# A change to a kernel

A Trainium2 kernel in Tile for eight cores. Each change is traced through the code before it is run; then its result is given, and at the end why.

## The inputs

From the reference program:

~~~python
kernel_name = 'mk_adj_preln_d2_adj_r2_fe60d5'
~~~

The reference program's inputs, by name, type and shape, before any split over the cores:

~~~text
x: bfloat16 [64, 128, 128]
adj: bfloat16 [128, 128]
L0_gnn_W: bfloat16 [128, 384]
L1_gnn_Wg0: bfloat16 [128, 128]
L1_gnn_bg0: bfloat16 [128]
L1_gnn_Wg1: bfloat16 [128, 128]
L1_gnn_bg1: bfloat16 [128]
L1_gnn_Wih: bfloat16 [4, 512, 128]
L1_gnn_Whh: bfloat16 [4, 512, 128]
L1_gnn_bih: bfloat16 [4, 512]
L1_gnn_bhh: bfloat16 [4, 512]
~~~

## The kernel

This version passes the check below.

~~~python
import numpy as np
import ml_dtypes
from contextlib import ExitStack
from concourse import bass, mybir
F32 = mybir.dt.float32
BF16 = mybir.dt.bfloat16
ACT = mybir.ActivationFunctionType
ALU = mybir.AluOpType
AX = mybir.AxisListType
ET = mybir.EngineType
NG = 4
GB = 2
NT = GB * 128
HEADS = 4
HD = 32
NEG = -1.0e30
EPS = 1e-5
ORDER = (1, 0, 3, 2)
LAT = {("PE", "ACT"): .2, ("PE", "DVE"): .2, ("PE", "PE"): 0.0, ("DVE", "DVE"): .13,
       ("ACT", "ACT"): .15, ("POOL", "POOL"): .12}
BIAS = (4.5, 3.0, 1.5, 0.0)
EPS_T = 0.05
PEN = {"PE": 0.0, "ACT": 0.1, "DVE": 0.0, "POOL": 0.0}
class Plan:
    def __init__(self):
        self.ops = []
        self.lastw = {}
        self.readers = {}
    def op(self, engs, reads, writes, fn, g=None, at=0.0, name="", pri=None):
        i = len(self.ops)
        preds = set()
        for r in reads:
            if r in self.lastw:
                preds.add(self.lastw[r])
        for w in writes:
            if w in self.lastw:
                preds.add(self.lastw[w])
            preds.update(self.readers.get(w, ()))
        preds.discard(i)
        for r in reads:
            self.readers.setdefault(r, set()).add(i)
        for w in writes:
            self.lastw[w] = i
            self.readers[w] = set()
        self.ops.append(dict(engs=engs, preds=preds, fn=fn, g=g, at=at, name=name, pri=pri))
        return i
    def schedule(self):
        ops = self.ops
        n = len(ops)
        succ = [[] for _ in range(n)]
        for i, o in enumerate(ops):
            for p in o["preds"]:
                succ[p].append(i)
        rank = [0.0] * n
        for i in range(n - 1, -1, -1):
            d = min(ops[i]["engs"].values())
            rank[i] = d + max((rank[s] + .17 for s in succ[i]), default=0.0)
        pri = [o["pri"] if o["pri"] is not None else rank[i] + (BIAS[o["g"]] if o["g"] is not None else 0.0)
               for i, o in enumerate(ops)]
        left = [len(o["preds"]) for o in ops]
        ready = [i for i in range(n) if not left[i]]
        free, done, eng, order = {}, [0.0] * n, [None] * n, []
        while ready:
            cand = []
            for i in ready:
                best = None
                for e, d in ops[i]["engs"].items():
                    st = max(free.get(e, 0.0), ops[i]["at"])
                    for p in ops[i]["preds"]:
                        st = max(st, done[p] + LAT.get((eng[p], e), .17))
                    if best is None or st + d + PEN[e] < best[3]:
                        best = (st + d, st, e, st + d + PEN[e])
                cand.append((best[1], best[2], best[0], i))
            t0, e0 = min(cand)[:2]
            _, i, st, fin = max((pri[i], i, st, fin) for st, e, fin, i in cand if e == e0 and st <= t0 + EPS_T)
            done[i], eng[i] = fin, e0
            free[e0] = fin
            order.append((st, len(order), i, e0))
            ready.remove(i)
            for s in succ[i]:
                left[s] -= 1
                if not left[s]:
                    ready.append(s)
        order.sort()
        self.makespan = max(done)
        return [(i, e, st) for st, _, i, e in order]
def input_shard_spec():
    return {"x": (("core_a", "core_b", "hbm"), None, None)}
def _consts():
    ident = np.eye(128, dtype=np.float32)
    sel = np.zeros((128, 4), np.float32)
    for k in range(8):
        sel[k, ORDER.index(k % 4)] = 1.0
    sel = np.repeat(sel[:, :, None], 128, axis=2)
    nsel = np.zeros((128, HEADS, 128), np.float32)
    for k in range(HEADS):
        nsel[k, k, :] = -1.0
    perm = np.zeros((128, GB, 4, 64), np.float32)
    for b in range(GB):
        for t in range(128):
            perm[t, b, t % 4, b * 32 + t // 4] = 1.0
    return ident, np.concatenate([nsel.reshape(128, -1), sel.reshape(128, -1), perm.reshape(128, -1), np.zeros((128, 64), np.float32)],
                                 axis=1)
def kernel(tc, ins, outs):
    nc = tc.nc
    out = outs[0]
    bf = ml_dtypes.bfloat16
    id_np, c_np = _consts()
    id_d = nc.inline_tensor(id_np.astype(bf), name="c_id")
    c_d = nc.inline_tensor(c_np.astype(bf), name="c_cst")
    outv = out.rearrange("(r g b) (t q) d -> g (b t) r (q d)", r=8, g=NG, q=4)
    P = Plan()
    ENG = {"PE": nc.tensor, "ACT": nc.scalar, "DVE": nc.vector, "POOL": nc.gpsimd}
    mm = nc.tensor.matmul
    def act_ps(n):
        return n / 1200 + .051
    def act_sb(n):
        return n / 1200 + .093
    def dve(n, rate=1):
        return n / (960 * rate) + .066
    def pe(n):
        return n / 1950
    with ExitStack() as es:
        cst = es.enter_context(tc.sbuf_pool(name="cst", bufs=1))
        psM = es.enter_context(tc.psum_pool(name="psM", bufs=1))
        def ctile(shape, dt, name):
            return cst.tile(shape, dt, name=name)
        x_sb = [ctile([128, GB, 128], BF16, f"x{g}") for g in range(NG)]
        ident = ctile([128, 128], BF16, "ident")
        cc_sb = ctile([128, 1600], BF16, "cc_sb")
        adj = ctile([128, 128], BF16, "adj")
        adjT = ctile([128, 128], BF16, "adjT")
        w = ctile([128, 384], BF16, "w")
        wg = ctile([128, 2, 128], BF16, "wg")
        bgr = ctile([128, 2, 128], BF16, "bgr")
        wihT = ctile([128, 4, 512], BF16, "wihT")
        whhT = ctile([128, 3, 512], BF16, "whhT")
        b8 = ctile([128, 4, 128], BF16, "b8")
        mhalf = ctile([128, GB], F32, "mhalf")
        mask = ctile([128, 128], BF16, "mask")
        maskT = ctile([128, 128], BF16, "maskT")
        zsrc = ctile([128, 512], BF16, "zsrc")
        nsel = cc_sb[:, 0:512].rearrange("p (a b) -> p a b", a=4)
        sel = cc_sb[:, 512:1024].rearrange("p (a b) -> p a b", a=4)
        def pm(b, q):
            c0 = 1024 + (b * 4 + q) * 64
            return cc_sb[:, c0:c0 + 128]
        kz = [ctile([128, HEADS, GB, 128], BF16, f"kz{g}") for g in range(NG)]
        mx = [[ctile([128, 128], BF16, f"mx{g}{b}") for b in range(GB)] for g in range(NG)]
        Hw = [ctile([128, 2 * NT], BF16, f"Hw{g}") for g in range(NG)]
        v1 = [ctile([128, GB, HEADS, HD + 1], BF16, f"v1{g}") for g in range(NG)]
        evAll = [ctile([64, NG, 8, n], BF16, f"ev{n}") for n in (384, 128)]
        evA, evB = [[t[:, g] for g in range(NG)] for t in evAll]
        def rep(ap2, n):
            return ap2.unsqueeze(1).to_broadcast([ap2.shape[0], n, ap2.shape[1]])
        def flat(ap):
            return ap.rearrange("p a b -> p (a b)")
        nc.scalar.preload_act_table(ACT.Exp)
        xin = ins["x"]
        def ldx(g, eng):
            eng.dma_start(out=x_sb[g][:], in_=xin[g * GB:(g + 1) * GB].rearrange("b t d -> t b d"))
        nc.gpsimd.memset(zsrc[:].bitcast(F32), 0.0)
        nc.gpsimd.memset(mhalf[:], -0.5)
        nc.gpsimd.memset(b8[:].rearrange("p a b -> p (a b)").bitcast(F32), 0.0)
        ldx(0, nc.sync)
        nc.scalar.dma_start(out=ident[:], in_=id_d[:, :])
        nc.sync.dma_start(out=w[:], in_=ins["L0_gnn_W"][:, :])
        nc.scalar.dma_start(out=adj[:], in_=ins["adj"][:, :])
        ldx(1, nc.sync)
        ldx(2, nc.sync)
        ldx(3, nc.sync)
        nc.sync.dma_start_transpose(out=adjT[:], in_=ins["adj"][:, :])
        nc.sync.dma_start(out=cc_sb[:], in_=c_d[:, :])
        nc.sync.dma_start(out=wg[:, 0, :], in_=ins["L1_gnn_Wg0"][:, :])
        nc.sync.dma_start(out=bgr[:, 0, :], in_=ins["L1_gnn_bg0"][:].partition_broadcast(128))
        nc.sync.dma_start(out=wg[:, 1, :], in_=ins["L1_gnn_Wg1"][:, :])
        nc.sync.dma_start(out=bgr[:, 1, :], in_=ins["L1_gnn_bg1"][:].partition_broadcast(128))
        nc.sync.dma_start(out=b8[0:4], in_=ins["L1_gnn_bih"][:, :].rearrange("p (g k) -> g p k", g=4))
        nc.sync.dma_start(out=b8[4:8], in_=ins["L1_gnn_bhh"][:, :].rearrange("p (g k) -> g p k", g=4))
        for p in range(4):
            nc.sync.dma_start_transpose(out=wihT[:, p, :], in_=ins["L1_gnn_Wih"][p])
            if p:
                nc.sync.dma_start_transpose(out=whhT[:, p - 1, :], in_=ins["L1_gnn_Whh"][p])
        EXPS = [f"exp{g}{b}" for g in range(NG) for b in range(GB)]
        T_X = (2.5, 3.6, 4.0, 4.4)
        def wx(p, slot):
            q = ORDER[slot]
            return wihT[:, p, q * 128:(q + 1) * 128]
        def wh(p, slot):
            q = ORDER[slot]
            return whhT[:, p - 1, q * 128:(q + 1) * 128]
        for g in range(NG):
            P.op({"POOL": .56, "DVE": .55}, [], [f"kz{g}"],
                 lambda e, g=g: ENG[e].memset(kz[g][:].rearrange("p a b c -> p (a b c)").bitcast(F32), 0.0), g=g)
            for b in range(GB):
                P.op({"POOL": .1}, [], [f"m{g}{b}"],
                     lambda e, g=g, b=b: ENG[e].memset(mx[g][b][:].bitcast(F32), 0.0), g=g)
            P.op({"POOL": .16}, [], [f"Hpad{g}"],
                 lambda e, g=g: ENG[e].memset(Hw[g][:, NT:].bitcast(F32), 0.0), g=g, at=4.0 + g)
            P.op({"POOL": .08}, [], [f"v1{g}"],
                 lambda e, g=g: ENG[e].memset(v1[g][:, :, :, HD:HD + 1], 1.0), g=g)
        P.op({"DVE": .13}, [], ["mask"],
             lambda e: nc.vector.tensor_scalar(mask[:], adj[:], 0.0, NEG, ALU.is_equal, ALU.mult), at=3.4, g=0)
        P.op({"DVE": .13}, [], ["maskT"],
             lambda e: nc.vector.tensor_scalar(maskT[:], adjT[:], 0.0, NEG, ALU.is_equal, ALU.mult), at=5.5, g=0)
        wb = {}
        def warm(k):
            if not wb:
                wb["t"] = psM.tile([128, 512], F32, tag=f"ps{NG - 1}1", name="warm")
            for _ in range(k):
                mm(wb["t"][:], zsrc[:, 0:128], zsrc[:], start=True, stop=True)
        P.op({"PE": .3 + .427 * 9}, [], [f"ps{NG - 1}1"], lambda e: warm(9))
        for _ in range(7):
            P.op({"PE": .263}, [], [f"ps{NG - 1}1"], lambda e: warm(1), pri=-10.0)
        def evac(g, dst_key, dst, src_key, src, n, relu=False, half=False, name=""):
            def fn(e):
                if e == "ACT":
                    nc.scalar.activation(dst(), src(), ACT.Relu if relu else ACT.Copy)
                elif relu:
                    nc.vector.tensor_scalar_max(dst(), src(), 0.0)
                else:
                    nc.vector.tensor_copy(dst(), src())
            P.op({"ACT": act_ps(n), "DVE": dve(n, 2 if half else 1)}, [src_key], [dst_key], fn, g=g, name=name)
        def lnorm(g, src, skey, dst, dkey, nm, at=0.0):
            st = ctile([128, GB, 6], F32, f"{nm}st{g}")
            mv = ctile([128, GB, 2], F32, f"{nm}mv{g}")
            rs = ctile([128, GB], F32, f"{nm}rs{g}")
            ve = ctile([128, GB], F32, f"{nm}ve{g}")
            for b in range(GB):
                P.op({"DVE": .2}, [skey], [f"{nm}st{g}{b}"],
                     lambda e, b=b: nc.vector.bn_stats(st[:, b, :], src[:, b, :]), g=g, at=at)
            for b in range(GB):
                P.op({"DVE": .08}, [f"{nm}st{g}{b}"], [f"{nm}mv{g}{b}"],
                     lambda e, b=b: nc.vector.bn_aggr(mv[:, b, :], st[:, b, :]), g=g)
            P.op({"DVE": .07, "POOL": .11}, [f"{nm}mv{g}{b}" for b in range(GB)], [f"{nm}ve{g}"],
                 lambda e: ENG[e].tensor_scalar_add(ve[:], mv[:, :, 1], EPS), g=g)
            P.op({"POOL": .67}, [f"{nm}ve{g}"], [f"{nm}rs{g}"],
                 lambda e: nc.gpsimd.tensor_tensor(rs[:], ve[:], mhalf[:], ALU.pow), g=g)
            P.op({"DVE": .07}, [f"{nm}rs{g}"], [f"{nm}nm{g}", f"{nm}ve{g}"],
                 lambda e: nc.vector.scalar_tensor_tensor(ve[:], mv[:, :, 0], -1.0, rs[:], ALU.mult, ALU.mult), g=g)
            for b in range(GB):
                def f(e, b=b):
                    if e == "ACT":
                        nc.scalar.activation(dst[:, b, :], src[:, b, :], ACT.Relu, bias=ve[:, b:b + 1],
                                             scale=rs[:, b:b + 1])
                    else:
                        ENG[e].tensor_scalar(dst[:, b, :], src[:, b, :], rs[:, b:b + 1], ve[:, b:b + 1],
                                             ALU.mult, ALU.add)
                        if nm == "b":
                            ENG[e].tensor_scalar_max(dst[:, b, :], dst[:, b, :], 0.0)
                opt = {"ACT": .386, "DVE": .223, "POOL": .77} if nm == "a" else {"ACT": .386, "DVE": .45}
                P.op(opt, [f"{nm}nm{g}", skey], [f"{dkey}{b}"], f, g=g)
        def bank(g, j):
            return f"ps{g}{j}"
        def newps(g, j, box, shape, dt=F32):
            box["t"] = psM.tile(shape, dt, tag=bank(g, j), name=f"q{g}{j}")
            return box["t"]
        def front(g):
            xg = x_sb[g]
            A, B = bank(g, 0), bank(g, 1)
            xn = ctile([128, GB, 128], BF16, f"xn{g}")
            lnorm(g, xg, f"x{g}", xn, f"xn{g}", "a", at=T_X[g])
            bx1 = {}
            hT = ctile([128, GB, 128], BF16, f"hT{g}")
            def f(e):
                t = newps(g, 0, bx1, [128, GB, 128], BF16)
                for b in range(GB):
                    nc.tensor.transpose(t[:, b, :], xn[:, b, :], ident[:])
            P.op({"PE": 2 * pe(128)}, [f"xn{g}{b}" for b in range(GB)], [A], f, g=g)
            evac(g, f"hT{g}", lambda: hT[:], A, lambda: bx1["t"][:], 256, relu=True, half=True)
            bx2 = {}
            qk = ctile([128, 2, GB, 128], BF16, f"qk{g}")
            def f(e):
                t = newps(g, 1, bx2, [128, 2, GB, 128])
                mm(t[:, 0], w[:, 0:128], hT[:], start=True, stop=False, skip_group_check=True)
                mm(t[:, 1], w[:, 128:256], hT[:], start=False, stop=True, skip_group_check=True)
            P.op({"PE": 2 * pe(256)}, [f"hT{g}"], [B], f, g=g)
            evac(g, f"qk{g}", lambda: qk[:], B, lambda: bx2["t"][:], 512)
            for h in range(HEADS):
                r = slice(32 * h, 32 * h + 32)
                P.op({"DVE": .135, "POOL": .34}, [f"qk{g}", f"kz{g}"], [f"kz{g}{h}"],
                     lambda e, r=r, h=h: ENG[e].tensor_copy(kz[g][r, h], qk[r, 1]), g=g)
            bx3 = {}
            def f(e):
                t = newps(g, 0, bx3, [128, GB, 128])
                for b in range(GB):
                    mm(t[:, b, :], hT[:, b, :], w[:, 256:384], start=True, stop=True)
            P.op({"PE": pe(256)}, [f"hT{g}"], [A], f, g=g)
            evac(g, f"v1{g}", lambda: v1[g][:, :, :, 0:HD], A,
                 lambda: bx3["t"][:].rearrange("p b (h d) -> p b h d", h=HEADS), 256)
            kzs = [f"kz{g}{h}" for h in range(HEADS)]
            mT = [ctile([128, 128], BF16, f"mT{g}{b}") for b in range(GB)]
            eT = ctile([128, GB, HEADS, 128], BF16, f"eT{g}")
            for b in range(GB):
                bk = bank(g, b)
                bs, bm, bt = {}, {}, {}
                def f(e, b=b, bs=bs):
                    t = newps(g, b, bs, [128, HEADS, 128])
                    mm(t[:], ident[:], rep(mask[:], HEADS), start=True, stop=False)
                    mm(t[:], qk[:, 0, b, :], kz[g][:, :, b, :], start=False, stop=True)
                P.op({"PE": 2 * pe(512)}, ["mask", f"qk{g}"] + kzs, [bk], f, g=g)
                P.op({"DVE": .602}, [bk], [f"m{g}{b}"],
                     lambda e, b=b, bs=bs: nc.vector.tensor_reduce(mx[g][b][:, 0:HEADS], bs["t"][:], AX.X, ALU.max), g=g)
                def f(e, b=b, bm=bm):
                    t = newps(g, b, bm, [128, 128], BF16)
                    nc.tensor.transpose(t[:], mx[g][b][:], ident[:])
                P.op({"PE": pe(128)}, [f"m{g}{b}"], [bk], f, g=g)
                def f(e, b=b, bm=bm):
                    if e == "ACT":
                        nc.scalar.copy(mT[b][:], bm["t"][:])
                    else:
                        nc.vector.tensor_copy(mT[b][:], bm["t"][:])
                P.op({"DVE": .135, "ACT": .158}, [bk], [f"mT{g}{b}"], f, g=g)
                def f(e, b=b, bt=bt):
                    t = newps(g, b, bt, [128, HEADS, 128])
                    mm(t[:], ident[:], rep(maskT[:], HEADS), start=True, stop=False, skip_group_check=True)
                    for h in range(HEADS):
                        mm(t[:, h, :], kz[g][:, h, b, :], qk[:, 0, b, :], start=False, stop=False,
                           skip_group_check=True)
                P.op({"PE": pe(512) + 4 * pe(128)}, ["maskT", f"qk{g}"] + kzs, [bk], f, g=g)
                def f(e, b=b, bt=bt):
                    for h in range(HEADS):
                        mm(bt["t"][:, h, :], nsel[:, h, :], mT[b][:], start=False, stop=True,
                           skip_group_check=True)
                P.op({"PE": 4 * pe(128)}, [f"mT{g}{b}"], [bk], f, g=g, at=7.0)
                P.op({"ACT": act_ps(512)}, [bk], [f"eT{g}{b}", f"exp{g}{b}"],
                     lambda e, b=b, bt=bt: nc.scalar.activation(eT[:, b], bt["t"][:], ACT.Exp,
                                                                scale=float(1.0 / np.sqrt(HD))), g=g)
            x2 = ctile([128, GB, 128], BF16, f"x2{g}")
            at = ctile([128, GB, HEADS, HD], BF16, f"at{g}")
            rd = ctile([128, GB, HEADS, 1], F32, f"rd{g}")
            for b in range(GB):
                bk = bank(g, b)
                bo = {}
                def f(e, b=b, bo=bo):
                    t = newps(g, b, bo, [128, HEADS, HD + 1])
                    for h in range(HEADS):
                        mm(t[:, h, :], eT[:, b, h, :], v1[g][:, b, h, :], start=True, stop=True)
                P.op({"PE": 4 * pe(33)}, [f"eT{g}{b}", f"v1{g}"], [bk], f, g=g)
                P.op({"DVE": .08}, [bk], [f"rd{g}{b}"],
                     lambda e, b=b, bo=bo: nc.vector.reciprocal(rd[:, b], bo["t"][:, :, HD:HD + 1]), g=g)
                P.op({"DVE": dve(128)}, [bk, f"rd{g}{b}"], [f"at{g}{b}"],
                     lambda e, b=b, bo=bo: nc.vector.tensor_tensor(
                         at[:, b], bo["t"][:, :, 0:HD], rd[:, b].to_broadcast([128, HEADS, HD]), ALU.mult), g=g)
            P.op({"DVE": dve(256, 2), "POOL": .62}, [f"at{g}{b}" for b in range(GB)], [f"x2{g}"],
                 lambda e: ENG[e].tensor_tensor(x2[:], at[:].rearrange("p b h d -> p b (h d)"), xg[:], ALU.add), g=g)
            h2 = ctile([128, GB, 128], BF16, f"h2{g}")
            lnorm(g, x2, f"x2{g}", h2, f"h2{g}", "b")
            bu = {}
            uT = ctile([128, GB, 128], BF16, f"uT{g}")
            def f(e):
                t = newps(g, 0, bu, [128, GB, 128])
                for b in range(GB):
                    mm(t[:, b, :], h2[:, b, :], adjT[:], start=True, stop=True)
            P.op({"PE": pe(256)}, [f"h2{g}{b}" for b in range(GB)], [A], f, g=g)
            evac(g, f"uT{g}", lambda: uT[:], A, lambda: bu["t"][:], 256)
            bz = {}
            z1 = ctile([128, GB, 128], BF16, f"z1{g}")
            def f(e):
                t = newps(g, 1, bz, [128, GB, 128])
                mm(t[:], bgr[:, 0, :], rep(adjT[:], GB), start=True, stop=False)
            P.op({"PE": pe(256)}, [], [B], f, g=g)
            P.op({"PE": pe(256)}, [f"uT{g}"], [B],
                 lambda e: mm(bz["t"][:], wg[:, 0, :], uT[:], start=False, stop=True), g=g)
            evac(g, f"z1{g}", lambda: z1[:], B, lambda: bz["t"][:], 256, relu=True)
            by = {}
            y2 = ctile([128, GB, 128], BF16, f"y2{g}")
            def f(e):
                t = newps(g, 0, by, [128, GB, 128])
                for b in range(GB):
                    mm(t[:, b, :], z1[:, b, :], wg[:, 1, :], start=True, stop=True)
            P.op({"PE": pe(256)}, [f"z1{g}"], [A], f, g=g)
            evac(g, f"y2{g}", lambda: y2[:], A, lambda: by["t"][:], 256)
            b2 = {}
            gt = ctile([128, GB, 128], BF16, f"gt{g}")
            def f(e):
                t = newps(g, 1, b2, [128, GB, 128])
                mm(t[:], bgr[:, 1, :], rep(adjT[:], GB), start=True, stop=False)
            P.op({"PE": pe(256)}, [], [B], f, g=g)
            def f(e):
                for b in range(GB):
                    mm(b2["t"][:, b, :], y2[:, b, :], adjT[:], start=False, stop=(b == GB - 1))
            P.op({"PE": pe(256)}, [f"y2{g}"], [B], f, g=g)
            evac(g, f"gt{g}", lambda: gt[:], B, lambda: b2["t"][:], 256, relu=True)
            return x2, gt
        def act(g, func, dst, src, reads, writes, dur, scale=1.0):
            P.op({"ACT": dur}, reads, writes, lambda e: nc.scalar.activation(dst(), src(), func, scale=scale), g=g)
        def tt(g, dst, a, b, op, reads, writes, n):
            P.op({"DVE": dve(n, 2)}, reads, writes, lambda e: nc.vector.tensor_tensor(dst(), a(), b(), op), g=g)
        def lstm(g, x2, gt):
            A, B = bank(g, 0), bank(g, 1)
            H = Hw[g][:, 0:NT].rearrange("h (b t) -> h b t", b=GB)
            def Hq(q):
                return Hw[g][:, q:2 * NT:4]
            ba, bb = {}, {}
            def f(e):
                t = newps(g, 0, ba, [128, 2, GB, 128])
                mm(t[:], b8[:, 0, :], sel[:, 1:3, :].unsqueeze(2).to_broadcast([128, 2, GB, 128]),
                   start=True, stop=False, skip_group_check=True)
            P.op({"PE": pe(512)}, [], [A], f, g=g)
            def f(e):
                t = newps(g, 1, bb, [128, GB, 128])
                mm(t[:], b8[:, 0, :], rep(sel[:, 3, :], GB), start=True, stop=False, skip_group_check=True)
                mm(t[:], wx(0, 3), gt[:], start=False, stop=True, skip_group_check=True)
            P.op({"PE": 2 * pe(256)}, [f"gt{g}"], [B], f, g=g)
            def f(e):
                for s in (1, 2):
                    mm(ba["t"][:, s - 1], wx(0, s), gt[:], start=False, stop=True, skip_group_check=True)
            P.op({"PE": 2 * pe(256)}, [f"gt{g}"], [A], f, g=g)
            s1 = ctile([128, 4, NT], BF16, f"s1{g}")
            tc1 = ctile([128, NT], BF16, f"tc1{g}")
            k = f"p1{g}"
            act(g, ACT.Tanh, lambda: s1[:, 2], lambda: flat(bb["t"][:]), [B], [k + "g"], act_ps(256))
            act(g, ACT.Sigmoid, lambda: s1[:, 0:2], lambda: ba["t"][:].rearrange("p s a b -> p s (a b)"), [A] + EXPS,
                [k + "io"], act_ps(512))
            tt(g, lambda: s1[:, 3], lambda: s1[:, 0], lambda: s1[:, 2], ALU.mult, [k + "g", k + "io"], [k + "c"], 256)
            act(g, ACT.Tanh, lambda: tc1[:], lambda: s1[:, 3], [k + "c"], [k + "t"], act_sb(256))
            tt(g, lambda: Hw[g][:, 0:NT], lambda: s1[:, 1], lambda: tc1[:], ALU.mult, [k + "t", k + "io"], [f"H{g}"], 256)
            ths = [ctile([128, 5 * 128], BF16, f"th{g}{i}") for i in range(2)]
            abt = ctile([128, 256], BF16, f"ab{g}")
            tct = [ctile([128, 128], BF16, f"tc{g}{i}") for i in range(2)]
            hnt = [ctile([128, 128], BF16, f"hn{g}{i}") for i in range(2)]
            step = 0
            for p in range(2, 5):
                if p == 4:
                    bA = {}
                    oa = ctile([64, 384], BF16, f"oa{g}")
                    cA = (step + 1) % 2
                    def f(e):
                        t = newps(g, cA, bA, [128, 3, 128])
                        for q in range(3):
                            for b in range(GB):
                                mm(t[:, q, :], pm(b, q), x2[:, b, :], start=(q == 0 and b == 0), stop=False,
                                   skip_group_check=True)
                        for q in range(3):
                            mm(t[:, q, :], Hq(q), ident[:], start=False, stop=True, skip_group_check=True)
                    P.op({"PE": 9 * pe(128)}, [f"x2{g}", f"H{g}"], [bank(g, cA)], f, g=g)
                    evac(g, f"oa{g}", lambda: oa[:], bank(g, cA), lambda: flat(bA["t"][0:64]), 384)
                    send(g, f"oa{g}", oa, evA[g], 0, outv[g][:, :, 0:384])
                nw = 128 // p
                N = GB * nw
                hkey = hprev = None
                for j in range(p):
                    s0 = 1 if j == 0 else 0
                    ci, ni = step % 2, (step + 1) % 2
                    th = ths[ci][:, 0:5 * N].rearrange("p (a b) -> p a b", a=5)
                    thn = ths[ni][:, 0:5 * N].rearrange("p (a b) -> p a b", a=5)
                    ab = abt[:, 0:2 * N].rearrange("p (a b) -> p a b", a=2)
                    tcv, hn = tct[ci][:, 0:N], hnt[ci][:, 0:N]
                    bk = bank(g, ci)
                    K = f"th{g}{ci}"
                    KN = f"th{g}{ni}"
                    xs = H[:, :, 0:nw * p].rearrange("h b (k p) -> h b k p", p=p)[:, :, :, j]
                    bx = {}
                    def f(e, bx=bx, ci=ci, p=p, s0=s0, N=N):
                        t = newps(g, ci, bx, [128, 4, N])
                        mm(t[:, s0:4, :], b8[:, p - 1, :], sel[:, s0:4, 0:N], start=True, stop=False,
                           skip_group_check=True)
                    P.op({"PE": pe((4 - s0) * N)}, [], [bk], f, g=g)
                    def f(e, bx=bx, p=p, s0=s0, xs=xs):
                        for s in range(s0, 4):
                            mm(bx["t"][:, s, :].rearrange("p (a b) -> p a b", a=GB), wx(p - 1, s), xs, start=False,
                               stop=True, skip_group_check=True)
                    P.op({"PE": pe((4 - s0) * N)}, [f"H{g}"], [bk], f, g=g)
                    if j:
                        def f(e, bx=bx, p=p, hprev=hprev):
                            for s in (3, 0, 1, 2):
                                mm(bx["t"][:, s, :], wh(p - 1, s), hprev, start=False, stop=True,
                                   skip_group_check=True)
                        P.op({"PE": pe(4 * N)}, [hkey], [bk], f, g=g)
                    act(g, ACT.Sigmoid, lambda th=th, s0=s0: th[:, s0:3], lambda bx=bx, s0=s0: bx["t"][:, s0:3],
                        [bk], [K + "s"], act_ps((3 - s0) * N))
                    act(g, ACT.Tanh, lambda th=th: th[:, 4], lambda bx=bx: bx["t"][:, 3], [bk], [K + "g"], act_ps(N))
                    if j == 0:
                        tt(g, lambda thn=thn: thn[:, 3], lambda th=th: th[:, 1], lambda th=th: th[:, 4], ALU.mult,
                           [K + "s", K + "g"], [KN + "c"], N)
                    else:
                        tt(g, lambda ab=ab: ab, lambda th=th: th[:, 0:2], lambda th=th: th[:, 3:5], ALU.mult,
                           [K + "s", K + "g", K + "c"], [f"ab{g}"], 2 * N)
                        tt(g, lambda thn=thn: thn[:, 3], lambda ab=ab: ab[:, 0], lambda ab=ab: ab[:, 1], ALU.add,
                           [f"ab{g}"], [KN + "c"], N)
                    act(g, ACT.Tanh, lambda tcv=tcv: tcv, lambda thn=thn: thn[:, 3], [KN + "c"], [f"tc{g}{ci}"],
                        act_sb(N))
                    if j < p - 1:
                        tt(g, lambda hn=hn: hn, lambda th=th: th[:, 2], lambda tcv=tcv: tcv, ALU.mult,
                           [K + "s", f"tc{g}{ci}"], [f"hn{g}{ci}"], N)
                        hprev, hkey = hn, f"hn{g}{ci}"
                    else:
                        def v2(ap):
                            return ap.rearrange("p (a b) -> p a b", a=GB)
                        tt(g, lambda xs=xs: xs, lambda th=th: v2(th[:, 2]), lambda tcv=tcv: v2(tcv), ALU.mult,
                           [K + "s", f"tc{g}{ci}"], [f"H{g}"], N)
                    step += 1
            bp = {}
            c = step % 2
            bk = bank(g, c)
            ob = ctile([64, 128], BF16, f"ob{g}")
            def f(e):
                t = newps(g, c, bp, [128, 128])
                for b in range(GB):
                    mm(t[:], pm(b, 3), x2[:, b, :], start=(b == 0), stop=False)
            P.op({"PE": 2 * pe(128)}, [f"x2{g}"], [bk], f, g=g)
            P.op({"PE": pe(128)}, [f"H{g}"], [bk],
                 lambda e: mm(bp["t"][:], Hq(3), ident[:], start=False, stop=True), g=g)
            evac(g, f"ob{g}", lambda: ob[:], bk, lambda: bp["t"][0:64], 128)
            send(g, f"ob{g}", ob, evB[g], 1, outv[g][:, :, 384:512])
        def send(g, key, src, dst, k, view):
            def f(e):
                cc = coll["cc"]
                sem = cc.sems[2 * g + k]
                inc = cc.remote_dma_broadcast_einops(dst, src[:], remote_sem=sem, repeat="R p f -> S p R f")
                cc.wait_inc(sem, inc, acquire=[dst])
                nc.sync.dma_start(out=view, in_=dst)
            P.op({"POOL": .6}, [key, "coll"], [], f, g=g)
        coll = {}
        def opencoll(e):
            for t in evAll:
                nc.gpsimd.tensor_copy(t[0:1, :, 0, 0:1], whhT[0:1, 2, 0:NG].unsqueeze(2))
            coll["cc"] = es.enter_context(tc.collective(
                replica_groups=[list(range(8))], shared_outs=[t[:] for t in evAll], sems=2 * NG))
        fr = [front(g) for g in range(NG)]
        P.op({"POOL": .3}, [], ["coll"], opencoll, at=20.0)
        for g in range(NG):
            lstm(g, *fr[g])
        sched = P.schedule()
        with tc.manual_schedule(engines={ET.PE, ET.Activation, ET.DVE, ET.Pool}):
            for i, e, _ in sched:
                P.ops[i]["fn"](e)
~~~

## The check

Each version is built for the chip and then run in the instruction-level simulator with its race detector on. The run must end, and the outputs must be finite and agree with the reference within bounds. A version can fail by a data race, a semaphore race, a deadlock, NaN or inf, wrong values, a read of memory that it has not written, or a refusal by the build. The simulator fills memory that was never written with NaN and refuses most reads of bytes that still belong to an earlier tile. Tile gives a tile its slot at its first write; tiles of one tag take their slots in the order in which the code first writes them, while other ready work may be reordered; a deadlock over slots is found when the kernel is built. The race detector takes semaphore waits and drains, with what follows from them, as order. Queue order serves between TensorE's matmuls and transposes, except in the row-tile case below; on another engine it does not order a compute instruction's write after an earlier compute instruction's read, whatever the distance. It also counts as data races, when nothing orders them, two engines on one PSUM bank and 32-partition quadrant, reads included; two matmuls from different row tiles of one tiling mode into one bank and quadrant; and two Pool instructions in which different Q7 cores both read or both write the same 16 partitions, the cores being counted from each operand's start partition. A wait on an engine's compute instruction covers its earlier compute instructions. Most reads of SBUF or PSUM bytes last written under another tensor's name are refused, padding included.

## Change 1, to the kernel above

~~~diff
--- before.py
+++ after.py
@@ -17,10 +17,10 @@
 EPS = 1e-5
 ORDER = (1, 0, 3, 2)
 LAT = {("PE", "ACT"): .2, ("PE", "DVE"): .2, ("PE", "PE"): 0.0, ("DVE", "DVE"): .13,
-       ("ACT", "ACT"): .15, ("POOL", "POOL"): .12}
+       ("ACT", "ACT"): .15, ("POOL", "POOL"): .12, ("POOL", "DMA"): .35, ("DMA", "SP"): .32, ("SP", "DMA"): .65}
 BIAS = (4.5, 3.0, 1.5, 0.0)
 EPS_T = 0.05
-PEN = {"PE": 0.0, "ACT": 0.1, "DVE": 0.0, "POOL": 0.0}
+PEN = {"PE": 0.0, "ACT": 0.1, "DVE": 0.0, "POOL": 0.0, "DMA": 0.0, "SP": 0.0}
 class Plan:
     def __init__(self):
         self.ops = []
@@ -92,14 +92,11 @@
     for k in range(8):
         sel[k, ORDER.index(k % 4)] = 1.0
     sel = np.repeat(sel[:, :, None], 128, axis=2)
-    nsel = np.zeros((128, HEADS, 128), np.float32)
-    for k in range(HEADS):
-        nsel[k, k, :] = -1.0
     perm = np.zeros((128, GB, 4, 64), np.float32)
     for b in range(GB):
         for t in range(128):
             perm[t, b, t % 4, b * 32 + t // 4] = 1.0
-    return ident, np.concatenate([nsel.reshape(128, -1), sel.reshape(128, -1), perm.reshape(128, -1), np.zeros((128, 64), np.float32)],
+    return ident, np.concatenate([sel.reshape(128, -1), perm.reshape(128, -1), np.zeros((128, 64), np.float32)],
                                  axis=1)
 def kernel(tc, ins, outs):
     nc = tc.nc
@@ -127,7 +124,7 @@
             return cst.tile(shape, dt, name=name)
         x_sb = [ctile([128, GB, 128], BF16, f"x{g}") for g in range(NG)]
         ident = ctile([128, 128], BF16, "ident")
-        cc_sb = ctile([128, 1600], BF16, "cc_sb")
+        cc_sb = ctile([128, 1088], BF16, "cc_sb")
         adj = ctile([128, 128], BF16, "adj")
         adjT = ctile([128, 128], BF16, "adjT")
         w = ctile([128, 384], BF16, "w")
@@ -140,13 +137,11 @@
         mask = ctile([128, 128], BF16, "mask")
         maskT = ctile([128, 128], BF16, "maskT")
         zsrc = ctile([128, 512], BF16, "zsrc")
-        nsel = cc_sb[:, 0:512].rearrange("p (a b) -> p a b", a=4)
-        sel = cc_sb[:, 512:1024].rearrange("p (a b) -> p a b", a=4)
+        sel = cc_sb[:, 0:512].rearrange("p (a b) -> p a b", a=4)
         def pm(b, q):
-            c0 = 1024 + (b * 4 + q) * 64
+            c0 = 512 + (b * 4 + q) * 64
             return cc_sb[:, c0:c0 + 128]
         kz = [ctile([128, HEADS, GB, 128], BF16, f"kz{g}") for g in range(NG)]
-        mx = [[ctile([128, 128], BF16, f"mx{g}{b}") for b in range(GB)] for g in range(NG)]
         Hw = [ctile([128, 2 * NT], BF16, f"Hw{g}") for g in range(NG)]
         v1 = [ctile([128, GB, HEADS, HD + 1], BF16, f"v1{g}") for g in range(NG)]
         evAll = [ctile([64, NG, 8, n], BF16, f"ev{n}") for n in (384, 128)]
@@ -192,9 +187,6 @@
         for g in range(NG):
             P.op({"POOL": .56, "DVE": .55}, [], [f"kz{g}"],
                  lambda e, g=g: ENG[e].memset(kz[g][:].rearrange("p a b c -> p (a b c)").bitcast(F32), 0.0), g=g)
-            for b in range(GB):
-                P.op({"POOL": .1}, [], [f"m{g}{b}"],
-                     lambda e, g=g, b=b: ENG[e].memset(mx[g][b][:].bitcast(F32), 0.0), g=g)
             P.op({"POOL": .16}, [], [f"Hpad{g}"],
                  lambda e, g=g: ENG[e].memset(Hw[g][:, NT:].bitcast(F32), 0.0), g=g, at=4.0 + g)
             P.op({"POOL": .08}, [], [f"v1{g}"],
@@ -271,46 +263,36 @@
             bx2 = {}
             qk = ctile([128, 2, GB, 128], BF16, f"qk{g}")
             def f(e):
-                t = newps(g, 1, bx2, [128, 2, GB, 128])
+                t = newps(g, 1, bx2, [128, 2, GB, 128], BF16)
                 mm(t[:, 0], w[:, 0:128], hT[:], start=True, stop=False, skip_group_check=True)
                 mm(t[:, 1], w[:, 128:256], hT[:], start=False, stop=True, skip_group_check=True)
             P.op({"PE": 2 * pe(256)}, [f"hT{g}"], [B], f, g=g)
-            evac(g, f"qk{g}", lambda: qk[:], B, lambda: bx2["t"][:], 512)
+            evac(g, f"qk{g}", lambda: qk[:], B, lambda: bx2["t"][:], 512, half=True)
             for h in range(HEADS):
                 r = slice(32 * h, 32 * h + 32)
                 P.op({"DVE": .135, "POOL": .34}, [f"qk{g}", f"kz{g}"], [f"kz{g}{h}"],
                      lambda e, r=r, h=h: ENG[e].tensor_copy(kz[g][r, h], qk[r, 1]), g=g)
             bx3 = {}
             def f(e):
-                t = newps(g, 0, bx3, [128, GB, 128])
+                t = newps(g, 0, bx3, [128, GB, 128], BF16)
                 for b in range(GB):
                     mm(t[:, b, :], hT[:, b, :], w[:, 256:384], start=True, stop=True)
             P.op({"PE": pe(256)}, [f"hT{g}"], [A], f, g=g)
             evac(g, f"v1{g}", lambda: v1[g][:, :, :, 0:HD], A,
-                 lambda: bx3["t"][:].rearrange("p b (h d) -> p b h d", h=HEADS), 256)
+                 lambda: bx3["t"][:].rearrange("p b (h d) -> p b h d", h=HEADS), 256, half=True)
             kzs = [f"kz{g}{h}" for h in range(HEADS)]
-            mT = [ctile([128, 128], BF16, f"mT{g}{b}") for b in range(GB)]
+            mn = ctile([128, GB, HEADS], BF16, f"mn{g}")
             eT = ctile([128, GB, HEADS, 128], BF16, f"eT{g}")
             for b in range(GB):
                 bk = bank(g, b)
-                bs, bm, bt = {}, {}, {}
+                bs, bt = {}, {}
                 def f(e, b=b, bs=bs):
                     t = newps(g, b, bs, [128, HEADS, 128])
                     mm(t[:], ident[:], rep(mask[:], HEADS), start=True, stop=False)
                     mm(t[:], qk[:, 0, b, :], kz[g][:, :, b, :], start=False, stop=True)
                 P.op({"PE": 2 * pe(512)}, ["mask", f"qk{g}"] + kzs, [bk], f, g=g)
                 P.op({"DVE": .602}, [bk], [f"m{g}{b}"],
-                     lambda e, b=b, bs=bs: nc.vector.tensor_reduce(mx[g][b][:, 0:HEADS], bs["t"][:], AX.X, ALU.max), g=g)
-                def f(e, b=b, bm=bm):
-                    t = newps(g, b, bm, [128, 128], BF16)
-                    nc.tensor.transpose(t[:], mx[g][b][:], ident[:])
-                P.op({"PE": pe(128)}, [f"m{g}{b}"], [bk], f, g=g)
-                def f(e, b=b, bm=bm):
-                    if e == "ACT":
-                        nc.scalar.copy(mT[b][:], bm["t"][:])
-                    else:
-                        nc.vector.tensor_copy(mT[b][:], bm["t"][:])
-                P.op({"DVE": .135, "ACT": .158}, [bk], [f"mT{g}{b}"], f, g=g)
+                     lambda e, b=b, bs=bs: nc.vector.tensor_reduce(mn[:, b, :], bs["t"][:], AX.X, ALU.max, negate=True), g=g)
                 def f(e, b=b, bt=bt):
                     t = newps(g, b, bt, [128, HEADS, 128])
                     mm(t[:], ident[:], rep(maskT[:], HEADS), start=True, stop=False, skip_group_check=True)
@@ -320,15 +302,14 @@
                 P.op({"PE": pe(512) + 4 * pe(128)}, ["maskT", f"qk{g}"] + kzs, [bk], f, g=g)
                 def f(e, b=b, bt=bt):
                     for h in range(HEADS):
-                        mm(bt["t"][:, h, :], nsel[:, h, :], mT[b][:], start=False, stop=True,
+                        mm(bt["t"][:, h, :], mn[:, b, h:h + 1].to_broadcast([128, 128]), ident[:], start=False, stop=True,
                            skip_group_check=True)
-                P.op({"PE": 4 * pe(128)}, [f"mT{g}{b}"], [bk], f, g=g, at=7.0)
+                P.op({"PE": 4 * pe(128)}, [f"m{g}{b}"], [bk], f, g=g)
                 P.op({"ACT": act_ps(512)}, [bk], [f"eT{g}{b}", f"exp{g}{b}"],
                      lambda e, b=b, bt=bt: nc.scalar.activation(eT[:, b], bt["t"][:], ACT.Exp,
                                                                 scale=float(1.0 / np.sqrt(HD))), g=g)
             x2 = ctile([128, GB, 128], BF16, f"x2{g}")
             at = ctile([128, GB, HEADS, HD], BF16, f"at{g}")
-            rd = ctile([128, GB, HEADS, 1], F32, f"rd{g}")
             for b in range(GB):
                 bk = bank(g, b)
                 bo = {}
@@ -337,11 +318,10 @@
                     for h in range(HEADS):
                         mm(t[:, h, :], eT[:, b, h, :], v1[g][:, b, h, :], start=True, stop=True)
                 P.op({"PE": 4 * pe(33)}, [f"eT{g}{b}", f"v1{g}"], [bk], f, g=g)
-                P.op({"DVE": .08}, [bk], [f"rd{g}{b}"],
-                     lambda e, b=b, bo=bo: nc.vector.reciprocal(rd[:, b], bo["t"][:, :, HD:HD + 1]), g=g)
-                P.op({"DVE": dve(128)}, [bk, f"rd{g}{b}"], [f"at{g}{b}"],
+                P.op({"DVE": dve(128)}, [bk], [f"at{g}{b}"],
                      lambda e, b=b, bo=bo: nc.vector.tensor_tensor(
-                         at[:, b], bo["t"][:, :, 0:HD], rd[:, b].to_broadcast([128, HEADS, HD]), ALU.mult), g=g)
+                         at[:, b], bo["t"][:, :, 0:HD], bo["t"][:, :, HD:HD + 1].to_broadcast([128, HEADS, HD]),
+                         ALU.divide), g=g)
             P.op({"DVE": dve(256, 2), "POOL": .62}, [f"at{g}{b}" for b in range(GB)], [f"x2{g}"],
                  lambda e: ENG[e].tensor_tensor(x2[:], at[:].rearrange("p b h d -> p b (h d)"), xg[:], ALU.add), g=g)
             h2 = ctile([128, GB, 128], BF16, f"h2{g}")
@@ -349,11 +329,11 @@
             bu = {}
             uT = ctile([128, GB, 128], BF16, f"uT{g}")
             def f(e):
-                t = newps(g, 0, bu, [128, GB, 128])
+                t = newps(g, 0, bu, [128, GB, 128], BF16)
                 for b in range(GB):
                     mm(t[:, b, :], h2[:, b, :], adjT[:], start=True, stop=True)
             P.op({"PE": pe(256)}, [f"h2{g}{b}" for b in range(GB)], [A], f, g=g)
-            evac(g, f"uT{g}", lambda: uT[:], A, lambda: bu["t"][:], 256)
+            evac(g, f"uT{g}", lambda: uT[:], A, lambda: bu["t"][:], 256, half=True)
             bz = {}
             z1 = ctile([128, GB, 128], BF16, f"z1{g}")
             def f(e):
@@ -366,11 +346,11 @@
             by = {}
             y2 = ctile([128, GB, 128], BF16, f"y2{g}")
             def f(e):
-                t = newps(g, 0, by, [128, GB, 128])
+                t = newps(g, 0, by, [128, GB, 128], BF16)
                 for b in range(GB):
                     mm(t[:, b, :], z1[:, b, :], wg[:, 1, :], start=True, stop=True)
             P.op({"PE": pe(256)}, [f"z1{g}"], [A], f, g=g)
-            evac(g, f"y2{g}", lambda: y2[:], A, lambda: by["t"][:], 256)
+            evac(g, f"y2{g}", lambda: y2[:], A, lambda: by["t"][:], 256, half=True)
             b2 = {}
             gt = ctile([128, GB, 128], BF16, f"gt{g}")
             def f(e):
@@ -411,7 +391,7 @@
             tc1 = ctile([128, NT], BF16, f"tc1{g}")
             k = f"p1{g}"
             act(g, ACT.Tanh, lambda: s1[:, 2], lambda: flat(bb["t"][:]), [B], [k + "g"], act_ps(256))
-            act(g, ACT.Sigmoid, lambda: s1[:, 0:2], lambda: ba["t"][:].rearrange("p s a b -> p s (a b)"), [A] + EXPS,
+            act(g, ACT.Sigmoid, lambda: s1[:, 0:2], lambda: ba["t"][:].rearrange("p s a b -> p s (a b)"), [A, "sig"],
                 [k + "io"], act_ps(512))
             tt(g, lambda: s1[:, 3], lambda: s1[:, 0], lambda: s1[:, 2], ALU.mult, [k + "g", k + "io"], [k + "c"], 256)
             act(g, ACT.Tanh, lambda: tc1[:], lambda: s1[:, 3], [k + "c"], [k + "t"], act_sb(256))
@@ -511,7 +491,10 @@
                 inc = cc.remote_dma_broadcast_einops(dst, src[:], remote_sem=sem, repeat="R p f -> S p R f")
                 cc.wait_inc(sem, inc, acquire=[dst])
                 nc.sync.dma_start(out=view, in_=dst)
-            P.op({"POOL": .6}, [key, "coll"], [], f, g=g)
+            P.op({"POOL": .1}, [key, "coll"], [f"snt{g}{k}"], f, g=g)
+            P.op({"DMA": (1.09, .364)[k]}, [f"snt{g}{k}"], [f"rcv{g}{k}"], None, g=g)
+            P.op({"SP": .55}, [f"rcv{g}{k}"], [f"iss{g}{k}"], None, g=g)
+            P.op({"DMA": (1.16, .73)[k]}, [f"iss{g}{k}"], [f"out{g}{k}"], None, g=g)
         coll = {}
         def opencoll(e):
             for t in evAll:
@@ -520,9 +503,11 @@
                 replica_groups=[list(range(8))], shared_outs=[t[:] for t in evAll], sems=2 * NG))
         fr = [front(g) for g in range(NG)]
         P.op({"POOL": .3}, [], ["coll"], opencoll, at=20.0)
+        P.op({"ACT": 1.29}, EXPS, ["sig"], lambda e: nc.scalar.preload_act_table(ACT.Sigmoid))
         for g in range(NG):
             lstm(g, *fr[g])
         sched = P.schedule()
         with tc.manual_schedule(engines={ET.PE, ET.Activation, ET.DVE, ET.Pool}):
             for i, e, _ in sched:
-                P.ops[i]["fn"](e)
+                if P.ops[i]["fn"]:
+                    P.ops[i]["fn"](e)
~~~

### Trace

1. Hunks in order.
 - `LAT` and `PEN` gain `"DMA"` and `"SP"` entries (host-side numbers only).
 - `_consts` drops `nsel`; `cc_sb` shrinks from 1600 to 1088 columns, `sel` moves to 0:512, and `pm` uses base 512.
 - `mx` and its Pool memsets go.
 - `qk`, `v1`, `uT` and `y2` PSUM tiles (tags `ps{g}0`/`ps{g}1`) become BF16, with `half=True` on the evacuations.
 - `mn{g}` [128, 2, 4] BF16 replaces `mx`, `mT` and the PE transpose; the reduce gets `negate=True`; the max-subtract matmul takes `mn` as a broadcast stationary operand and `ident` as the moving one; `at=7.0` is dropped.
 - `rd` and the reciprocal go; one `tensor_tensor` with `ALU.divide` replaces them.
 - The `EXPS` reads become the key `"sig"`, written by a new ACT table preload.
 - `send` gets placeholder ops with `fn` None, and the issue loop skips them.

2. Scheduler names. `PEN[e]` is indexed for every candidate engine, and "DMA" and "SP" are now present. `LAT.get(..., .17)` covers other pairs. Placeholder ops carry `None`, and `if P.ops[i]["fn"]:` skips them. No `ENG["SP"]` lookup occurs. This closes.

3. Constants. The concatenation is 4*128 + 2*4*64 + 64 = 512 + 512 + 64 = 1088, equal to the tile width. `pm(0,0)` covers 512:640. `pm(1,0)` covers 768:896. `pm(1,3)` starts at 512 + 7*64 = 960 and ends at 1088, exactly the end. `sel` is the first block in both places, and no reader of `nsel` remains. Closed.

4. Removal of `mx`. Does anything still read its padding? The memset existed because the 128-column transpose read columns 4 to 127. That transpose is gone, and `mn[:, b, :]` is wholly written (4 columns) by the reduce before `mn[:, b, h:h+1]` is read. The key `m{g}{b}` orders PE after DVE in the plan. Written first, under the same name.

5. Max-subtract arithmetic. The reduce over the last axis of [t, h, s] gives a value per (t, h), negated. The matmul is `lhsT.T @ rhs`: lhsT[k, m] = -max[k, h] for every m, and rhs = identity. So out[m, n] = -max[n, h]. The target `bt["t"][:, h, :]` has s on partitions and t on columns, so each column t receives -max of t. For h = 0 and h = 3 only the column of `mn` and the output slice change. The old form gave the same value through `nsel` and `mT`, both in bf16. The stationary pattern has column step 0, inside the range the Trainium skill gives for fast weight load. The values agree.

6. Bank reuse around it. For b = 0, `bs` sits in `ps{g}0`, the reduce reads that bank key, and the `bt` op writes it. `preds.update(self.readers.get(w, ()))` puts the reduce before `bt`. The removed `mT` copy takes its own bank wait with it and leaves none dangling. The `nsel` replacement writes the same key after the mask and score matmuls. For b = 1 the bank is `ps{g}1`, with the same chain.

7. Table preload. `"sig"` depends on all eight `EXPS`, and each first-pass Sigmoid reads `"sig"`, so the Exp-before-Sigmoid order is preserved transitively. The later Sigmoids depend on `H{g}`, which follows. The preload touches no tile named in the code. A Tanh issued before it costs at most a table load. No data question is left.

8. Send. The Pool call body is unchanged and still reads `key` and `"coll"`. The semaphore index is `2 * g + k`, 0 to 7, one per transfer. Only the modelled duration changes, so the Pool order can shift. Every core runs the same order. Nothing new waits.

9. BF16 matmul outputs. Is `newps(g, 1, bx2, [128, 2, GB, 128], BF16)` a legal target for a non-transpose `mm`? Size: 512 elements * 2 = 1024 bytes, inside a bank. `mm(t[:, 0], ...)` writes 256 bf16 columns. The page "PSUM — Partial Sum Buffer" of the Trainium skill says a matmul writes fp32 on trn2, that only transposes write the input dtype, and that bf16 matmul output belongs to a later chip. The passing code used BF16 PSUM only for `transpose` outputs (`bx1`, `bm`), which fits that exception. The diff adds four matmul targets outside it: `bx2`, `bx3`, `bu` and `by`. These operands are not allowed by that rule. First met at `bx2`, in `front(0)`, on every schedule.

10. Would numbers survive if it were let through? `t[:, 1]` is written with `start=False` after the first clears the bank's bits, so it would overwrite; the two halves are disjoint. `bx3`, `bu` and `by` use `start=True` per slice without accumulation, so no partial sum is lost. The rounding happens one step earlier, since the evacuations went to BF16 tiles anyway. Values would be unharmed; the matter is legality.

11. Divide. The lines read `bo["t"][:, :, 0:HD]` and `bo["t"][:, :, HD:HD + 1].to_broadcast([128, HEADS, HD])` as the two tensor inputs of one VectorE instruction, and `bo` is PSUM. The same page allows at most one PSUM tensor input per VectorE instruction; given two, the second is read as zeros without an error. The second is a [128, 4, 32] tensor view, not a pointer scalar, so the exemption does not apply. Before the change the second input was `rd` in SBUF. With zeros as denominator the chip would make inf, or the build would refuse the operand pair. All eight (g, b) instances have this form.

12. Space. Shrinking `cc_sb` and dropping `mx`, `mT` and `rd` exceeds the added `mn` of 16 bytes per partition for each group; PSUM tags are unchanged at eight. Nothing to sum.

13. Weighing. Two operand rules are broken on every schedule: bf16 output of ordinary matmuls, then two PSUM inputs to the divide. Both are visible when instructions are constructed, before any simulation. Whether the builder enforces either is not in the printed lines. The likeliest first failure is a refusal, at the `bx2` matmul.

Verdict before the run: the build refuses it (chance of passing: 27 in 100).

### Result

The version was refused by the build.

~~~text
AssertionError: matmul output must be fp32 out.dtype=bfloat16
~~~

## Trying a fix

Step 9 found it: `out.dtype=bfloat16` is the `BF16` that `newps` receives for the `bx2` matmuls; `bx3`, `bu` and `by` repeat it. All four need F32 tiles and full evacuation costs. Step 11's second PSUM divide input also needs SBUF, supplied by `rd`.

~~~diff
--- before.py
+++ after.py
@@ -264,9 +264,9 @@
             qk = ctile([128, 2, GB, 128], BF16, f"qk{g}")
             def f(e):
-                t = newps(g, 1, bx2, [128, 2, GB, 128], BF16)
+                t = newps(g, 1, bx2, [128, 2, GB, 128])
                 mm(t[:, 0], w[:, 0:128], hT[:], start=True, stop=False, skip_group_check=True)
                 mm(t[:, 1], w[:, 128:256], hT[:], start=False, stop=True, skip_group_check=True)
             P.op({"PE": 2 * pe(256)}, [f"hT{g}"], [B], f, g=g)
-            evac(g, f"qk{g}", lambda: qk[:], B, lambda: bx2["t"][:], 512, half=True)
+            evac(g, f"qk{g}", lambda: qk[:], B, lambda: bx2["t"][:], 512)
             for h in range(HEADS):
                 r = slice(32 * h, 32 * h + 32)
@@ -275,10 +275,10 @@
             bx3 = {}
             def f(e):
-                t = newps(g, 0, bx3, [128, GB, 128], BF16)
+                t = newps(g, 0, bx3, [128, GB, 128])
                 for b in range(GB):
                     mm(t[:, b, :], hT[:, b, :], w[:, 256:384], start=True, stop=True)
             P.op({"PE": pe(256)}, [f"hT{g}"], [A], f, g=g)
             evac(g, f"v1{g}", lambda: v1[g][:, :, :, 0:HD], A,
-                 lambda: bx3["t"][:].rearrange("p b (h d) -> p b h d", h=HEADS), 256, half=True)
+                 lambda: bx3["t"][:].rearrange("p b (h d) -> p b h d", h=HEADS), 256)
             kzs = [f"kz{g}{h}" for h in range(HEADS)]
             mn = ctile([128, GB, HEADS], BF16, f"mn{g}")
@@ -311,4 +311,5 @@
             x2 = ctile([128, GB, 128], BF16, f"x2{g}")
             at = ctile([128, GB, HEADS, HD], BF16, f"at{g}")
+            rd = ctile([128, GB, HEADS, 1], F32, f"rd{g}")
             for b in range(GB):
                 bk = bank(g, b)
@@ -319,8 +320,9 @@
                         mm(t[:, h, :], eT[:, b, h, :], v1[g][:, b, h, :], start=True, stop=True)
                 P.op({"PE": 4 * pe(33)}, [f"eT{g}{b}", f"v1{g}"], [bk], f, g=g)
-                P.op({"DVE": dve(128)}, [bk], [f"at{g}{b}"],
+                P.op({"DVE": .08}, [bk], [f"rd{g}{b}"],
+                     lambda e, b=b, bo=bo: nc.vector.reciprocal(rd[:, b], bo["t"][:, :, HD:HD + 1]), g=g)
+                P.op({"DVE": dve(128)}, [bk, f"rd{g}{b}"], [f"at{g}{b}"],
                      lambda e, b=b, bo=bo: nc.vector.tensor_tensor(
-                         at[:, b], bo["t"][:, :, 0:HD], bo["t"][:, :, HD:HD + 1].to_broadcast([128, HEADS, HD]),
-                         ALU.divide), g=g)
+                         at[:, b], bo["t"][:, :, 0:HD], rd[:, b].to_broadcast([128, HEADS, HD]), ALU.mult), g=g)
             P.op({"DVE": dve(256, 2), "POOL": .62}, [f"at{g}{b}" for b in range(GB)], [f"x2{g}"],
                  lambda e: ENG[e].tensor_tensor(x2[:], at[:].rearrange("p b h d -> p b (h d)"), xg[:], ALU.add), g=g)
@@ -330,9 +332,9 @@
             uT = ctile([128, GB, 128], BF16, f"uT{g}")
             def f(e):
-                t = newps(g, 0, bu, [128, GB, 128], BF16)
+                t = newps(g, 0, bu, [128, GB, 128])
                 for b in range(GB):
                     mm(t[:, b, :], h2[:, b, :], adjT[:], start=True, stop=True)
             P.op({"PE": pe(256)}, [f"h2{g}{b}" for b in range(GB)], [A], f, g=g)
-            evac(g, f"uT{g}", lambda: uT[:], A, lambda: bu["t"][:], 256, half=True)
+            evac(g, f"uT{g}", lambda: uT[:], A, lambda: bu["t"][:], 256)
             bz = {}
             z1 = ctile([128, GB, 128], BF16, f"z1{g}")
@@ -347,9 +349,9 @@
             y2 = ctile([128, GB, 128], BF16, f"y2{g}")
             def f(e):
-                t = newps(g, 0, by, [128, GB, 128], BF16)
+                t = newps(g, 0, by, [128, GB, 128])
                 for b in range(GB):
                     mm(t[:, b, :], z1[:, b, :], wg[:, 1, :], start=True, stop=True)
             P.op({"PE": pe(256)}, [f"z1{g}"], [A], f, g=g)
-            evac(g, f"y2{g}", lambda: y2[:], A, lambda: by["t"][:], 256, half=True)
+            evac(g, f"y2{g}", lambda: y2[:], A, lambda: by["t"][:], 256)
             b2 = {}
             gt = ctile([128, GB, 128], BF16, f"gt{g}")
~~~

Every ordinary matmul now writes F32. The largest restored tile, `bx2`, has 512 elements or 2048 bytes, exactly one bank, and the eight PSUM tags stay. `rd` adds 32 bytes per partition for each group, and the multiply has one PSUM input. The first refusal may have hidden a fault in `negate=True`, the broadcast stationary operand or the Sigmoid preload inside the manual schedule. Their printed shapes and dependences agree, so a pass is likelier. Chance of passing: 82 in 100.

The patched version passed the check.

The run confirms that the patched version builds and agrees with the reference; it was not run on a chip. The patch cures the fault, but gives up the BF16 PSUM tiles and the single divide. No run tested the `rd` hunk alone. "need F32 tiles and full evacuation costs" is half false: `half=True` alters only the scheduler's estimate. Naming `bx2` as the refused call is an inference: the message names no call.

## Why change 1 failed

The deciding rule is in the Trainium skill's "PSUM — Partial Sum Buffer": on trn2 TensorE writes fp32, except transposes, which write the input dtype. `bx1` stays legal in BF16 because only `nc.tensor.transpose` writes it. Before the change, the default `dt=F32` of `newps` protected the four matmul tiles.

On a chip. The build refuses this version, so no program exists and nothing reaches a chip.

The trace in hindsight. The forecast made before the first run was right. Step 9 decided it: it set the four BF16 targets against the fp32 output rule and separated them from the transposes. Its size in the same step, 512 elements * 2 = 1024 bytes, recounts.

Step 8's "Only the modelled duration changes" is too narrow: the send op also gains the key `snt{g}{k}` and a chain of three placeholder ops after it, which raise its rank in the scheduler. Naming `bx2` in `front(0)` as first is an inference, though a likely one within a group, where `bx3`, `bu` and `by` come after it in the data flow or the priority order. Step 13's doubt whether the builder enforces the output dtype is settled: it does.

Step 11's second fault, two PSUM tensor inputs to the `ALU.divide`, was not run, since the build stopped first and the patched version no longer has it: the reciprocal goes to `rd`, and the multiply takes `rd[:, b].to_broadcast([128, HEADS, HD])` from SBUF. Step 13's claim that this fault shows when instructions are constructed remains a guess.

To carry over. When a change gives a PSUM tile a dtype other than fp32, check whether each TensorE writer is a transpose or an ordinary matmul, because on trn2 an ordinary matmul writes fp32 and only a transpose writes its input's dtype. When a VectorE operand moves from SBUF to PSUM, count the instruction's PSUM tensor inputs: one is allowed, pointer scalars not counted.
